# A change to a kernel

A Trainium2 kernel in raw Bass. Each change is traced through the code before it is run; then its result is given, and at the end why.

## The inputs

The reference program's inputs, by name, type and shape:

~~~text
L0_attn_x: float32 [1, 2048, 128]
L0_attn_ln1_w: float32 [128]
L0_attn_mu_r: float32 [128]
L0_attn_mu_k: float32 [128]
L0_attn_mu_v: float32 [128]
L0_attn_mu_w: float32 [128]
L0_attn_mu_g: float32 [128]
L0_attn_Wr: float32 [128, 128]
L0_attn_Wk: float32 [128, 128]
L0_attn_Wv: float32 [128, 128]
L0_attn_Wg: float32 [128, 128]
L0_attn_Wo: float32 [128, 128]
L0_attn_w0: float32 [128]
L0_attn_wA: float32 [128, 64]
L0_attn_wB: float32 [64, 128]
L0_attn_u: float32 [16, 8]
L0_attn_gn_w: float32 [16, 8]
L0_attn_gn_b: float32 [16, 8]
L0_attn_ln2_w: float32 [128]
L0_attn_ffn_w1: float32 [128, 512]
L0_attn_ffn_w2: float32 [512, 128]
L0_ffn_w_switch: float32 [128, 8]
L0_ffn_b_switch: float32 [8]
L0_ffn_w1: float32 [8, 128, 512]
L0_ffn_b1: float32 [8, 512]
L0_ffn_w2: float32 [8, 512, 128]
L0_ffn_b2: float32 [8, 128]
L0_c: float32 [1, 128]
L0_wmod: float32 [128, 768]
L1_attn_in_proj_w: float32 [512, 128]
L1_attn_conv_w: float32 [256, 1, 4]
L1_attn_conv_b: float32 [256]
L1_attn_x_proj_w: float32 [296, 256]
L1_attn_dt_proj_w: float32 [256, 8]
L1_attn_dt_proj_b: float32 [256]
L1_attn_A_log: float32 [256, 16]
L1_attn_D_param: float32 [256]
L1_attn_out_proj_w: float32 [128, 256]
L1_ffn_gate_w: float32 [16, 128]
L1_ffn_expert_bias: float32 [16]
L1_ffn_w_gate: float32 [16, 128, 128]
L1_ffn_w_up: float32 [16, 128, 128]
L1_ffn_w_down: float32 [16, 128, 128]
L1_ffn_shared_gate_w: float32 [128, 128]
L1_ffn_shared_up_w: float32 [128, 128]
L1_ffn_shared_down_w: float32 [128, 128]
L1_c: float32 [1, 128]
L1_wmod: float32 [128, 768]
~~~

## The kernel

This version passes the check below. Parts that the changes do not touch are left out, as marked.

~~~python
import itertools
from contextlib import ExitStack
import concourse.bass as bass
from concourse import mybir
P = 128
T = 2048
N = 512
NCH = T // N
WD_AT = 38600
ARENA_W = WD_AT + 3 * 17 * P
NT = T // P
H, DK = 16, 8
# ... lines 13 to 19 left out
NS = 16
DI = 2
KC = 4
DTR = 8
E1, TOPK = 16, 8
NQ = NCH * NS
TURNS = NCH * (E1 + 1)
LAG = 4
LAST = NCH - 1
SIDE_STEPS = {"y_copy": ["y_copy_0", "y_copy_1"], "gated": ["gated_0", "gated_1"], "rsF": ["lnF", "rsF"], "turned": ["g_turned"]}
def chain(engine, names, first=NS):
# ... lines 31 to 36 left out
SIDE_AT = {
# ... lines 38 to 44 left out
    "dve": by_turn(chain("dve", [(10, "normF")]), [(NQ + 5, "gated", LAST), (NQ + 9, "x_mamba", LAST), (NQ + 15, "normF", LAST)],
                   [(start + k // pace, f"gating{k}", i) for i, (start, pace) in enumerate(((28, 1), (NQ + 1, 4), (NQ + 6, 1), (NQ + 20, 1))) for k in range(4)]),
    "pool": by_turn(chain("pool", [(1, "gated"), (7, "x_mamba"), (12, "x_lo")]), [(NQ + 20, "x_lo", LAST)]),
}
def side_names(name, i):
    if name.startswith("gating"):
        return G_LAST if name[-1] == "0" and i == LAST else G_STEPS[int(name[-1])]
    if name == "g_act" and i < LAST:
# ... lines 53 to 56 left out
TAKEN = -2.7182817e38
LAG_E = 3
W_SLOTS = 8
# ... lines 60 to 65 stand in the diff
           10: [("z0", 2)], 11: [("z1", 2)], 12: [("z0", 3)], 13: [("z1", 3)], 14: [("z0", 1)], 15: [("z1", 1)]}
GATE_ACT = {1: ("gate", 0, 1), 2: ("gate", 1, 1), 3: ("gate", 0, 2), 5: ("gate", 1, 2), 7: ("gate", 0, 3), 9: ("gate", 1, 3),
            10: ("z", 0, 2), 11: ("z", 1, 2), 12: ("z", 0, 3), 13: ("z", 1, 3), 14: ("z", 0, 1), 15: ("z", 1, 1)}
STEP_POOL = {4: ("dtg_0", 1), 6: ("dtg_1", 1), 8: ("du_0", 1), 10: ("du_1", 1), 12: ("z0_full", 2), 14: ("z1_full", 2), 15: ("z0_full", 3), 16: ("z1_full", 3),
             17: ("dtg_0", 2), 20: ("dtg_1", 2), 21: ("du_0", 2), 24: ("du_1", 2), 25: ("z0_full", 1), 28: ("z1_full", 1),
             29: ("dtg_0", 3), 32: ("dtg_1", 3), 36: ("du_0", 3), 40: ("du_1", 3)}
MID_AT, LO_AT = {0: 1, 1: 2, 2: 3}, {3: 1, 5: 2, 7: 3}
# ... lines 73 to 79 stand in the diff
CST = {"head_sum": P, "gn_mean": P, "gn_centre": P, "reduce": 2 * 32, "spread": DK * P}
CSTB = {"iota": E0 * CAP, "tri": P, "ones": P, "rank": NT * E0, "seg": NT * E0, "iota_p": E0, "b_switch": NT * E0,
        "w_switch": E0, "b1": E0 * NF, "b2": E0 * P}
WC = {"diag": DI * P, "in": 2 * DI * P, "xp": DI * (DI * P + 3 * 2 * NS + 3 * DTR), "dtp": DI * P, "out": DI * P, "gate": E1, "g_bias": NT // NCH * E1}
BC3 = 3 * 2 * NS
XPW = DI * P + 3 * 2 * NS + 3 * DTR
DT3 = slice(BC3, BC3 + 3 * DTR)
# ... lines 87 to 112 left out
def one(*steps):
    return [(s, 0) for s in steps]
def sequences():
    pe, act, dve, pool = [], [], [], []
    engines = {"pe": pe, "act": act, "dve": dve, "pool": pool}
# ... lines 118 to 218 left out
    raw, sp = (lambda i: [("bc_hi", i), ("dt_hi", i)]), (lambda i: [("sp_0", i), ("sp_1", i)])
# ... lines 220 to 227 left out
    add(dve, [("kept_x", 0), ("kept_x", 1)], sums(0), places(3), one("xb_zero"), [("kept_x", 2)], sums(1), norm_e(0), [("kept_x", 3)], sums(2), norm_e(1), sums(3), conv(0, 0), norm_e(2), conv(1, 0), norm_e(3),
        conv(0, 1), conv(1, 1), one("dt_w"), conv(0, 2), rest(0), conv(1, 2), conv(0, 3), rest(1), conv(1, 3), one("a_neg", "st_zero"), rest(2), [("bc_hi", LAST), ("bc_r1", LAST), ("dt_hi", LAST), ("dt_parts", LAST)],
# ... lines 230 to 234 left out
    def y_names(q):
        j, y = divmod(q - LAG, NS)
        return ([("Du1", 2)] if (j, y) == (2, 0) else []) + [(f"y{y}_{c}", j) for c in range(DI)]
    for q in range(NQ + TURNS + LAG_E):
        i, n = divmod(q, NS)
        m = q - NQ
# ... lines 241 to 250 stand in the diff
                pe += [("Du0", 0), ("Du1", 0)]
        else:
# ... lines 253 to 257 left out
        elif LAG <= q < NQ + LAG - 1:
            pe += y_names(q + (m > 0))
        if m >= LAG_E:
            pe.append((f"hd{(m - LAG_E) % (E1 + 1)}", (m - LAG_E) // (E1 + 1)))
# ... lines 262 to 265 left out
        if q in GATE_ACT:
            kind, c, j = GATE_ACT[q]
# ... lines 268 to 289 left out
        if 0 <= m < TURNS:
            dve += [(f"hh{e}", mi)] + ([(f"hw{e}", mi)] if e < E1 else [])
            pool.append((f"h_lo{e}", mi))
            if mi and e == LAG_E + 1:
                dve.append(("x_out", mi - 1))
    dve.append(("x_out", NCH - 1))
# ... lines 296 to 299 left out
R_STEPS = ["r_logit", "r_max", "r_hit", "r_rank", "r_best", "r_oh", "r_shift", "r_base", "r_cum", "r_pos", "r_own", "r_place", "r_slot", "r_kept"]
SCALE_STEPS = {3: "r_sum", 4: "r_recip", 5: "r_prob", 6: "r_pmax", 7: "r_precip", 8: "r_scale"}
# ... lines 302 to 308 stand in the diff
    ALU = mybir.AluOpType
    ACT = mybir.ActivationFunctionType
# ... lines 311 to 320 left out
    with ctx:
        def sb(name, shape, dt=f32):
            return ctx.enter_context(nc.sbuf_tensor(name, shape, dt))
        def sem(name):
            return ctx.enter_context(nc.semaphore(name))
        vec_loaded, core_loaded, wmod_loaded, cst_loaded, wa_loaded, cstb_loaded, wb_loaded, wc_loaded, out_stored = map(
            sem, ["vec_loaded", "core_loaded", "wmod_loaded", "cst_loaded", "wa_loaded", "cstb_loaded", "wb_loaded", "wc_loaded", "out_stored"])
        x_loaded = [sem(f"x_loaded{i}") for i in range(NCH)]
        rows = nc.dram_tensor("weight_rows", (NCH * E1, N), f32, kind="Internal").ap()
        rows_kept = sem("rows_kept")
# ... lines 331 to 336 stand in the diff
        order = {e: list(steps) for e, steps in SEQ.items()}
        def upto(step, i=0):
            engine, n = count[step, i]
            return finished[engine], n
        def done(step, i=0):
            engine, n = count[step, i]
            assert order[engine].pop(0) == (step, i), (step, i)
            return finished[engine], 1
        def turn(step, q):
            return upto(step.format(q % NS), q // NS)
# ... lines 347 to 352 left out
        X = sb("x", [P, T])
        vec = sb("vec", [P, len(VEC)])
        core = sb("core", [P, core_n])
# ... lines 356 to 364 stand in the diff
            pass
        def over_arena(name, at, n, dt):
# ... lines 367 to 370 left out
        def col(name):
            k = VEC.index(name)
            return vec[:, k:k + 1]
# ... lines 374 to 391 left out
        SV = T + 1
        S = area(0, DK * SV).rearrange("p (v t) -> p v t", v=DK)
# ... lines 394 to 419 left out
        place_at = (4100, WD_AT - E0 * N - 104, DK * SV + 3 * T)
# ... lines 421 to 438 left out
        te_at, xbp_at, wide_at = 8200, 12296, 16400
# ... lines 440 to 446 left out
        at = wide_at
        U, Z, DTG, DU = (area(at + j * DI * T, DI * T).rearrange("p (c t) -> p c t", c=DI) for j in range(4))
        at += 4 * DI * T
        ring = lambda buf, s: buf.rearrange("p (s t) -> p s t", s=s)
        CBR = ring(area(at, C_RING * N), C_RING)
        DBU = ring(area(at + C_RING * N, DBU_RING * N), DBU_RING)
        assert at + (C_RING + DBU_RING) * N <= WD_AT
# ... lines 454 to 457 left out
        assert raw_at + 2 * WD_STEP * P <= wide_at
        PRC = ring(area(prc_at, PR_RING * N), PR_RING)
# ... lines 460 to 466 stand in the diff
        HD, TF = Z[:, 0, :], Z[:, 1, :]
        x_parts = over_arena("x_parts", wide_at, 2 * T, f32r).rearrange("p (s t) -> p s t", s=2)
# ... lines 469 to 473 left out
        assert at + (2 * H_RING + 2) * N <= wide_at + 4 * DI * T
# ... lines 475 to 492 left out
        def ch(buf, i, off=0):
            return buf[:, i * N + off:(i + 1) * N + off]
        def half(h, i, rows=P):
            return ps[0:rows, (4 * h + i) * N:(4 * h + i + 1) * N]
        def bank(b, lo=0, hi=P):
            return ps[lo:hi, b * N:(b + 1) * N]
# ... lines 499 to 501 left out
        def bcast(col2, e):
            return col2.unsqueeze(2).to_broadcast([P, col2.shape[1], e])
# ... lines 504 to 507 left out
        def _(sp):
            sp.dma_start(core[:], core_in).then_inc(core_loaded, 16)
            for i in range(NCH):
                sp.dma_start(ch(X, i), ch(X_in, i)).then_inc(x_loaded[i], 16)
                if i == 0:
                    sp.dma_start(vec[:], vec_in).then_inc(vec_loaded, 16)
            sp.dma_start(wmod, wmod_in).then_inc(wmod_loaded, 16)
# ... lines 515 to 521 stand in the diff
            sp.dma_start(cstB, cstB_in).then_inc(cstb_loaded, 16)
            sp.dma_start(w1B, wB1_in).then_inc(wb_loaded, 16)
            sp.dma_start(w2B, wB2_in).then_inc(wb_loaded, 16)
            for k, (row, dst, landed) in enumerate((("slot_row", SLB, slots_loaded), ("scale_row", SCB, scales_loaded))):
                sp.wait_ge(*upto(row))
                sp.dma_start(token_rows[k].rearrange("c (t p) -> (c t) p", p=P), TOKEN_ROW[k]).then_inc(token_kept, 16)
# ... lines 528 to 538 stand in the diff
            def weight_row(i, e):
                r = i * E1 + e
                if e == 0:
                    sp.wait_ge(*upto("g_turned", i))
                    sp.dma_start(rows[i * E1:(i + 1) * E1, :], WT[i]).then_inc(rows_kept, 16)
                    sp.wait_ge(rows_kept, 16 * (i + 1))
                if r == 0:
                    sp.wait_ge(*upto("w_lo", WD_PARTS - 1))
                elif r == 3:
                    sp.wait_ge(*upto(f"sc{NS - 1}_1", NCH - 1))
                if r >= W_SLOTS:
                    sp.wait_ge(*upto(f"hw{(r - W_SLOTS) % E1}", (r - W_SLOTS) // E1))
                sp.dma_start(ROW[r % W_SLOTS], rows[i * E1 + e:i * E1 + e + 1, :].partition_broadcast(P)).then_inc(row_loaded[r % W_SLOTS], 16)
# ... lines 552 to 557 left out
            sp.wait_ge(out_stored, 16 * NCH)
        @block.tensor
        def _(pe):
# ... lines 561 to 602 left out
            def gn_var(i):
                pe.wait_ge(*upto("gn_sq", i))
                pe.wait_ge(*(column("scan{}", (2 * DK - 1) if i == 0 else NR - 1) if i % 2 == 0 else upto("o", LAST - 1 + i // 2)))
# ... lines 606 to 673 left out
            for i in range(NCH + 1):
# ... lines 675 to 682 left out
                if i == 1:
                    pe.wait_ge(*upto("f_x_hi", LAST))
# ... lines 685 to 701 left out
            def h_turn(t):
                nc.tensor.transpose(ps[:, 4 * N + t * P:4 * N + (t + 1) * P], HB[:, t * P:(t + 1) * P], CORE_("eye")).then_inc(*done("h_turn", t))
# ... lines 704 to 711 left out
            nc.tensor.transpose(bank(1, 0, NT)[:, 2 * P:3 * P], tiny(9), CORE_("eye")).then_inc(*done("slot_turn"))
            for t in range(NT):
                if t == SCALE_AT:
                    pe.wait_ge(*upto("r_scale"))
                    nc.tensor.transpose(bank(2, 0, NT)[:, 2 * P:3 * P], tiny(4), CORE_("eye")).then_inc(*done("scale_turn"))
# ... lines 717 to 771 left out
            combine(2)
            var_e(0)
# ... lines 774 to 780 stand in the diff
            xb(1)
            centre_e(3)
# ... lines 783 to 843 left out
            def y_sum(q):
# ... lines 845 to 847 left out
                for c in range(DI):
                    pe.wait_ge(*upto(f"sc{n}_{c}", i))
                    mm(bank(c + 2 * (i % 2)), CORE_("eye"), PRC[:, (2 * q + c) % PR_RING, :], start=False, stop=(n == NS - 1)).then_inc(*done(f"y{n}_{c}", i))
# ... lines 851 to 880 left out
            def g_turn(i):
# ... lines 882 to 884 left out
                elif i == 1:
                    pe.wait_ge(*upto("gated_1", LAST))
# ... lines 887 to 891 left out
                    last = nc.tensor.transpose(bank(TURN_BANK[i], 0, E1)[:, t * P:(t + 1) * P], WEIGHT(i)[:, t * E1:(t + 1) * E1], CORE_("eye"))
# ... lines 893 to 903 left out
            def down(m):
                i, e = divmod(m, E1 + 1)
                if e == 0:
                    pe.wait_ge(*(upto("x_out", i - 2) if i >= 2 else upto("lnF", LAST) if i else upto("g_w", 1)))
# ... lines 908 to 910 left out
            def gate_product(m):
                i, e = divmod(m, E1 + 1)
# ... lines 913 to 922 stand in the diff
            def up_product(m):
                i, e = divmod(m, E1 + 1)
                pe.wait_ge(*(weighted(m - 2) if m >= 2 else upto(f"st{NS - 1}_{m}", NCH - 1)))
                product(bank(6 + m % 2), 3 * e + 1, [ch(x_parts[:, p, :], i) for p in range(2)], None).then_inc(*done(f"hu{e}", i))
            pe.wait_ge(*upto("sp_1", 1))
            for q in range(NQ):
# ... lines 929 to 938 stand in the diff
                if q == 0:
                    d_u(0, 0)
                    d_u(1, 0)
                side_work(q)
            side_work(NQ)
            gate_product(0)
            y_sum(NQ - LAG)
            gate_product(1)
            y_sum(NQ - LAG + 1)
            up_product(0)
            for m in range(1, TURNS + LAG_E):
                side_work(NQ + m)
# ... lines 951 to 959 left out
        def _(act):
# ... lines 961 to 968 left out
            def rsqrt_of(k, h, buf, eps, waits, i):
# ... lines 970 to 973 left out
                A(ch(buf, i), ch(buf, i), ACT.Exp, scale=-0.5).then_inc(*done(f"rs{k}", i))
# ... lines 975 to 977 left out
            def evict(step, h, dst, func, waits, rows=P, scale=1.0):
                for i in range(NCH):
                    for w in waits:
                        act.wait_ge(*upto(w, i))
                    A(ch(dst, i)[0:rows], half(h, i, rows), func, scale=scale).then_inc(*done(step, i))
            nc.scalar.preload_act_table_set("natural_log_exp_and_others")
            act.wait_ge(vec_loaded, 16)
            A(mtmp[:, 0:2], vec[:, VEC.index("c0"):VEC.index("c1") + 1], ACT.Exp, scale=-1.0).then_inc(*done("c_exp"))
# ... lines 986 to 994 left out
            A(spread_r, C("spread"), ACT.Copy).then_inc(*done("spread_r"))
# ... lines 996 to 1000 left out
            def gn_gates(i):
# ... lines 1002 to 1004 left out
                A(ch(V, i), ch(G, i), ACT.Copy, scale=col("gn_b")).then_inc(*done("gn_b_gate", i))
                act.wait_ge(*upto("gn_b_gate", i))
                A(ch(G, i), ch(G, i), ACT.Copy, scale=col("gn_w")).then_inc(*done("gn_w_gate", i))
            def v_hi(i):
                act.wait_ge(*upto("v_copy", i))
                A(ch(v_parts[:, 0, :], i), ch(V, i), ACT.Copy).then_inc(*done("v_hi", i))
            def r_copy(i):
                act.wait_ge(*upto("r", i))
                A(ch(R, i), half(0, i), ACT.Copy).then_inc(*done("r_copy", i))
# ... lines 1014 to 1021 left out
            for i in range(NCH):
                act.wait_ge(*upto("lora_b", i))
                A(ch(DEC, i), half(0, i), ACT.Exp, bias=col("w0")).then_inc(*done("w_exp", i))
                act.wait_ge(*upto("w_exp", i))
                A(ch(DEC, i), ch(DEC, i), ACT.Exp, scale=-1.0).then_inc(*done("decay", i))
# ... lines 1027 to 1059 left out
            def rsqrt_c(i):
                b = bank(VAR_BANK[i])
                act.wait_ge(*upto("msC", i))
                A(b, b, ACT.Ln, bias=col("eps6")).then_inc(*done("lnC", i))
                act.wait_ge(*upto("lnC", i))
                A(b, b, ACT.Exp, scale=-0.5).then_inc(*done("rsC", i))
# ... lines 1066 to 1081 left out
            def f_hi(f, i):
# ... lines 1083 to 1085 left out
                A(f_parts[0][:, f, :], GEL[:, f, :], ACT.Copy).then_inc(*done(f"f_hi{f}", i))
# ... lines 1087 to 1101 left out
            def h_turned(q):
                act.wait_ge(*upto("h_turn", 4 * q + 3))
                A(ch(HT[:, 0, :], q), half(1, q), ACT.Copy).then_inc(*done("h_turned", q))
# ... lines 1105 to 1111 left out
            A(TOKEN_ROW[0], bank(1, 0, NT)[:, 2 * P:3 * P], ACT.Copy).then_inc(*done("slot_row"))
            act.wait_ge(*upto("scale_turn"))
            A(TOKEN_ROW[1], bank(2, 0, NT)[:, 2 * P:3 * P], ACT.Copy).then_inc(*done("scale_row"))
            act.wait_ge(*upto("dispatch", NT - 1))
            A(BUF[:, 0:N], bank(0), ACT.Copy).then_inc(*done("buf0"))
# ... lines 1117 to 1124 left out
            for e in range(E0):
                act.wait_ge(*upto("y_sum", e))
                A(YB[:, 0, e, :], Y32[:, e % 2, :], ACT.Copy).then_inc(*done("y_hi", e))
# ... lines 1128 to 1132 left out
            def xb_copy(i):
                for c in range(DI):
                    act.wait_ge(*upto(f"xb{c}", i))
                    A(XBP[:, c, i * N + 3:(i + 1) * N + 3], half(1 - c, i), ACT.Copy).then_inc(*done(f"xb{c}_copy", i))
                    A(half(1 - c, i), half(1 - c, i), ACT.Identity, scale=col(f"cw{c}_{KC - 1}"), bias=col(f"cb{c}")).then_inc(*done(f"xb{c}_scaled", i))
            def mod_e(i):
                act.wait_ge(*upto("normE", i))
                A(ch(HC, i), ch(HC, i), ACT.Identity, scale=modcol(1, CA), bias=modcol(1, SA)).then_inc(*done("modE", i))
            a0 = VEC.index("A0_0")
            A(ABASE[:], vec[:, a0:a0 + DI * NS], ACT.Exp).then_inc(*done("a_exp"))
            square_of("sqE", half(1, 0), TE, ["centreE"], 0)
            for i in range(NCH):
                rsqrt_of("E", 0, TE, col("eps5"), ["varE"], i)
# ... lines 1146 to 1150 left out
                    mod_e(i)
            nc.scalar.preload_act_table_set("silu_and_others")
# ... lines 1153 to 1159 stand in the diff
                    act.wait_ge(*upto(f"conv{c}_{KC - 2}", i))
                    A(ch(U[:, c, :], i), half(1 - c, i), ACT.Silu).then_inc(*done(f"u{c}", i))
# ... lines 1162 to 1164 left out
            def bc_mid(i):
                act.wait_ge(*upto("bc_r1", i))
                A(ch(BC, i)[0:64], ch(R1, i)[0:64], ACT.Copy).then_inc(*done("bc_mid", i))
            def gate_tanh(c, i):
                act.wait_ge(*upto(f"gate{c}", i))
                A(ch(DTG[:, c, :], i), half(c, 0) if i == 0 else bank(2 + c), ACT.Tanh, scale=0.5).then_inc(*done(f"gate{c}_tanh", i))
                if i:
                    act.wait_ge(*upto(f"gate{c}_tanh", i))
                    A(ch(DTG[:, c, :], i), ch(DTG[:, c, :], i), ACT.Identity, bias=col("two")).then_inc(*done(f"gate{c}_two", i))
            def softplus(i):
                for c in range(DI):
                    act.wait_ge(*upto(f"dt{c}", i))
                    A(step_size(c, i), half(c, i), ACT.Softplus, bias=col(f"dt_b{c}")).then_inc(*done(f"sp_{c}", i))
            def z_parts(c, i):
                act.wait_ge(*upto(f"z{c}", i))
                A(ZT[c, i], bank(2 + c), ACT.Tanh, scale=0.5).then_inc(*done(f"z{c}_tanh", i))
                A(ch(Z[:, c, :], i), bank(2 + c), ACT.Copy, scale=0.5).then_inc(*done(f"z{c}_half", i))
# ... lines 1182 to 1188 stand in the diff
            u(1)
            xb_copy(3)
# ... lines 1191 to 1206 left out
            def rs_f(i):
# ... lines 1208 to 1210 left out
                A(ch(TF, i), bank(2 * (i % 2)), ACT.Ln, bias=col("eps5")).then_inc(*done("lnF", i))
                act.wait_ge(*upto("lnF", i))
                A(ch(TF, i), ch(TF, i), ACT.Exp, scale=-0.5).then_inc(*done("rsF", i))
                if i == NCH - 1:
                    nc.scalar.preload_act_table_set("silu_and_others")
            def y_copy(i):
                for c in range(DI):
                    act.wait_ge(*upto(f"y{NS - 1}_{c}", i))
                    A(ch(U[:, c, :], i), bank(c + 2 * (i % 2)), ACT.Copy).then_inc(*done(f"y_copy_{c}", i))
            def gam(i):
                act.wait_ge(*upto("m_out", i))
                A(GAM(i), bank(2 * (i % 2)), ACT.Copy, scale=modcol(1, GA)).then_inc(*done("gam", i))
            def mod_f(i):
                act.wait_ge(*upto("normF", i))
                A(ch(HD, i), ch(HD, i), ACT.Identity, scale=modcol(1, CB), bias=modcol(1, SB_)).then_inc(*done("modF", i))
            def g_act(i):
                act.wait_ge(*upto("g_router", i))
                if i < LAST:
                    A(scores(i, 0), scores(i, 1), ACT.Exp, scale=-1.0).then_inc(*done("g_act", i))
                    act.wait_ge(*upto("g_act", i))
                    A(scores(i, 1), scores(i, 0), ACT.Identity, bias=col("one")).then_inc(*done("g_one", i))
                else:
                    A(scores(i, 0), scores(i, 1), ACT.Tanh, scale=0.5).then_inc(*done("g_act", i))
            def x_hi(i):
                act.wait_ge(*upto("modF", i))
                A(ch(x_parts[:, 0, :], i), ch(HD, i), ACT.Copy).then_inc(*done("x_hi", i))
# ... lines 1237 to 1250 stand in the diff
                        act.wait_ge(*turn(f"st{{}}_{c}", q - 1))
                    if n == 0:
# ... lines 1253 to 1260 stand in the diff
                act.wait_ge(wd_loaded[k], 16)
                if k == 0:
                    act.wait_ge(*upto("bc_lo", LAST))
                A(w_parts[0][:, wd_part(k), :], raw_part(k), ACT.Copy).then_inc(*done("w_hi", k))
            def turned(i):
                act.wait_ge(*upto("g_turn", i))
                if i:
                    act.wait_ge(*upto(f"y{NS - 1}_1", NCH - 1))
                A(WT[i], bank(TURN_BANK[i], 0, E1), ACT.Copy).then_inc(*done("g_turned", i))
            side = {"y_copy": y_copy, "gam": gam, "sqF": sq_f, "rsF": rs_f, "modF": mod_f, "g_act": g_act, "x_hi": x_hi, "turned": turned}
            def side_work(q):
                if q in GATE_ACT:
                    kind, c, i = GATE_ACT[q]
# ... lines 1274 to 1282 left out
            def h_hi(q):
# ... lines 1284 to 1287 left out
                A(HWP[:, 0, q % 4, :], (HW if e < E1 else HH)[:, q % H_RING, :], ACT.Copy).then_inc(*done(f"h_hi{e}", i))
# ... lines 1289 to 1299 left out
        def _(dve):
            tt, ts, stt = nc.vector.tensor_tensor, nc.vector.tensor_scalar, nc.vector.scalar_tensor_tensor
            red = nc.vector.tensor_reduce
            dve.wait_ge(*upto("c_exp"))
            ts(mtmp[:, 2:4], mtmp[:, 0:2], 1.0, None, ALU.add).then_inc(*done("c_one"))
# ... lines 1305 to 1307 left out
            tt(mtmp[:, 4:6], mtmp[:, 0:2], vec[:, VEC.index("c0"):VEC.index("c1") + 1], ALU.mult).then_inc(*done("c_silu"))
            def norm_of(k, h, dst, buf, layer, scale, shift, i):
                dve.wait_ge(*upto(f"rs{k}", i))
                tt(ch(dst, i), half(h, i), ch(buf, i), ALU.mult).then_inc(*done(f"norm{k}", i))
                dve.wait_ge(*upto(f"norm{k}", i))
                ts(ch(dst, i), ch(dst, i), modcol(layer, scale), modcol(layer, shift), ALU.mult, ALU.add).then_inc(*done(f"mod{k}", i))
# ... lines 1314 to 1316 left out
            def norm_a(i):
                dve.wait_ge(*upto("rsA", i))
                tt(ch(HLN, i), half(0, i), ch(T1, i), ALU.mult).then_inc(*done("normA", i))
            def mod_a(i):
                dve.wait_ge(*upto("normA", i))
                ts(ch(HLN, i), ch(HLN, i), modcol(0, CA), modcol(0, SA), ALU.mult, ALU.add).then_inc(*done("modA", i))
            m3 = mod[:].rearrange("p (k s) -> p k s", s=3)
            g3, a3, s3 = (mtmp[:, 8 + 4 * k:12 + 4 * k] for k in range(3))
            def mod_of(layer, copied, plus_one):
# ... lines 1326 to 1328 left out
                ts(m3[:, 2 * layer:2 * layer + 2, 1], m3[:, 2 * layer:2 * layer + 2, 1], 1.0, None, ALU.add).then_inc(*done(plus_one))
# ... lines 1330 to 1339 left out
            ts(g3, m3[:, :, 2], 0.0, None, ALU.is_ge).then_inc(*done("mod_sign"))
            dve.wait_ge(*upto("mod_sign"))
            ts(s3, g3, 2.0, -1.0, ALU.mult, ALU.add).then_inc(*done("mod_sign2"))
            stt(a3, m3[:, :, 2], -1.0, m3[:, :, 2], ALU.mult, ALU.max).then_inc(*done("mod_abs"))
            dve.wait_ge(*upto("mod_abs"))
            ts(a3, a3, GATE_FLOOR, None, ALU.max).then_inc(*done("mod_floor"))
            dve.wait_ge(*upto("mod_floor"))
            tt(m3[:, :, 2], s3, a3, ALU.mult).then_inc(*done("mod_gate"))
            dve.wait_ge(*upto("mod_gate"))
            dve.wait_ge(*upto("h1_zero"))
            def norm_b(i):
                dve.wait_ge(*upto("rsB", i))
                stt(ch(H1, i, 1), ch(HLN, i), col("ln1_w"), ch(T2, i), ALU.mult, ALU.mult).then_inc(*done("normB", i))
# ... lines 1353 to 1500 left out
            for t in range(NT):
# ... lines 1502 to 1505 left out
                ts(OH1[:, t % 2, :], CB_("iota"), SLOT[:, t:t + 1], None, ALU.is_equal).then_inc(*done("onehot", t))
# ... lines 1507 to 1517 left out
            def place(e, i):
# ... lines 1519 to 1521 left out
                ts(place_of(i)[:, e, :], ch(SLB, i), CB_("iota_p")[:, e:e + 1], None, ALU.is_equal).then_inc(*done(f"place{e}", i))
            e_relu(0)
            for e in range(E0):
                for j in range(3):
                    if j == 2:
# ... lines 1527 to 1529 left out
                        tt(Y32[:, e % 2, :], bank(2 + e % 2)[:, 0:P], CB_("b2")[:, e * P:(e + 1) * P], ALU.add).then_inc(*done("y_sum", e))
# ... lines 1531 to 1534 left out
                tt(YB[:, 1, e, :], Y32[:, e % 2, :], YB[:, 0, e, :].bitcast(f32), ALU.subtract).then_inc(*done("y_lo", e))
# ... lines 1536 to 1538 left out
            def moe_sums(i):
                dve.wait_ge(*upto("kept_x", i))
                dve.wait_ge(*upto(f"combine{E0 - 1}", i))
                tt(ch(HB, i), half(0, i), ch(HB, i), ALU.add).then_inc(*done("moe_sum", i))
# ... lines 1543 to 1545 left out
            def norm_e(i):
                dve.wait_ge(*upto("rsE", i))
                tt(ch(HC, i), half(1, i), ch(TE, i), ALU.mult).then_inc(*done("normE", i))
            def bc_r1(i):
                dve.wait_ge(*upto("bc_hi", i))
                tt(ch(R1, i)[0:BC3], half(1, i, BC3), ch(BC, i), ALU.subtract).then_inc(*done("bc_r1", i))
            def dt_parts(i):
                dve.wait_ge(*upto("dt_hi", i))
                stt(ch(DT_X, i), half(1, i)[DT3], col("x_low")[DT3], ch(DT_HI, i), ALU.mult, ALU.subtract).then_inc(*done("dt_parts", i))
# ... lines 1555 to 1584 left out
            dve.wait_ge(*upto("dt_w_hi"))
            stt(DT_W, WC_("dtp")[DT3], col("w_low")[DT3], DT_WHI, ALU.mult, ALU.subtract).then_inc(*done("dt_w"))
# ... lines 1587 to 1591 left out
            conv(1, 3)
            dve.wait_ge(*upto("a_exp"))
            ts(ABASE[:], ABASE[:], -0.5, None, ALU.mult).then_inc(*done("a_neg"))
# ... lines 1595 to 1601 stand in the diff
            for c in range(DI):
                dve.wait_ge(*upto(f"sp_{c}", 0))
                stt(ch(DTG[:, c, :], 0), ch(DTG[:, c, :], 0), 2.0, step_size(c, 0), ALU.add, ALU.mult).then_inc(*done(f"dtg_{c}", 0))
            def dbu(q):
                i, n = divmod(q, NS)
                dve.wait_ge(*upto(f"b{n}", i))
                if n == 0:
                    dve.wait_ge(*upto("du_1", i))
# ... lines 1610 to 1616 stand in the diff
                stt(ch(X, i), bank(2 * (i % 2)), modcol(1, GA), ch(X, i), ALU.mult, ALU.add).then_inc(*done("x_mamba", i))
            def norm_f(i):
                dve.wait_ge(*upto("rsF", i))
                tt(ch(HD, i), bank(2 * (i % 2) + 1), ch(TF, i), ALU.mult).then_inc(*done("normF", i))
            def gated(i):
                for c in range(DI):
                    dve.wait_ge(*upto(f"y{NS - 1}_{c}", i))
                    tt(ch(U[:, c, :], i), bank(c + 2 * (i % 2)), ch(Z[:, c, :], i), ALU.mult).then_inc(*done(f"gated_{c}", i))
            dbu(0)
            def states(q):
                i, n = divmod(q, NS)
                for c in range(DI):
                    k = 2 * n + c
                    dve.wait_ge(*upto(f"dec{n}_{c}", i))
                    dve.wait_ge(*upto(f"dbu{n}", i))
# ... lines 1632 to 1640 left out
            def gate_score(i):
# ... lines 1642 to 1644 left out
                else:
                    dve.wait_ge(*upto("g_act", i))
                    ts(scores(i, 0), scores(i, 0), 0.5, 0.5, ALU.mult, ALU.add).then_inc(*done("g_half", i))
            def gate_top(i):
                dve.wait_ge(*upto("g_score" if i < LAST else "g_half", i))
                tt(SELECT(i), scores(i, 0), WC_("g_bias"), ALU.add).then_inc(*done("g_sel", i))
# ... lines 1651 to 1681 left out
            for q in range(TURNS):
# ... lines 1683 to 1690 left out
                tt(bank(6 + k) if e < E1 else HH[:, h, :], bank(6 + k), SG[:, k, :], ALU.mult).then_inc(*done(f"hh{e}", i))
                if e < E1:
# ... lines 1693 to 1695 left out
                    tt(HW[:, h, :], bank(6 + k), ROW[r % W_SLOTS], ALU.mult).then_inc(*done(f"hw{e}", i))
# ... lines 1697 to 1700 left out
        def _(pool):
# ... lines 1702 to 1749 left out
            def bc_lo(i):
                pool.wait_ge(*upto("bc_mid", i))
                nc.gpsimd.tensor_tensor(ch(BC, i)[0:32], ch(R1, i)[0:32], ch(BC, i)[0:32], ALU.subtract).then_inc(*done("bc_lo", i))
# ... lines 1753 to 1755 left out
            def du(c, i):
# ... lines 1757 to 1759 left out
                mul(ch(DU[:, c, :], i), ch(U[:, c, :], i), step_size(c, i)).then_inc(*done(f"du_{c}", i))
# ... lines 1761 to 1772 left out
                nc.gpsimd.tensor_tensor(ch(X, i), GAM(i), ch(X, i), ALU.add).then_inc(*done("x_mamba", i))
            def times_c(q):
# ... lines 1775 to 1781 stand in the diff
            def x_lo(i):
                pool.wait_ge(*upto("x_hi", i))
# ... lines 1784 to 1788 left out
            def carry(q):
                i, n = divmod(q, NS)
# ... lines 1791 to 1820 left out
def kernel(**inputs):
# ... lines 1822 to 1829 left out
    vecs = dict(L0, u=L0["u"].reshape(-1), gn_w=by_value(L0["gn_w"].reshape(-1), 0), gn_b=by_value(L0["gn_b"].reshape(-1), 0),
                c0=a["L0_c"][0], c1=a["L1_c"][0], eps5=np.full(P, 1e-5, np.float32), eps6=np.full(P, 1e-6, np.float32), two=np.full(P, 2, np.float32), one=np.full(P, 1, np.float32))
# ... lines 1832 to 1844 left out
    xp = np.concatenate([gate_c, bc_c, bc_c, bc_c, dt_c, dt_c, dt_c], 2).transpose(1, 0, 2).reshape(P, -1)
    dtp = np.zeros((P, DI * P), np.float32)
    dtp[DT3] = np.tile(M["dt_proj_w"].T, (3, 1))
    diag = np.zeros((P, DI, P), np.float32)
    diag[np.arange(P), :, np.arange(P)] = M["D_param"].reshape(DI, P).T
    wc = {"diag": diag.reshape(P, -1), "in": M["in_proj_w"].T, "xp": xp, "dtp": dtp, "out": M["out_proj_w"].T.reshape(DI, P, P).transpose(1, 0, 2).reshape(P, -1),
# ... lines 1851 to 1853 left out
    wD = np.stack([np.concatenate([F1[n], sh]) for n, sh in zip(["w_gate", "w_up", "w_down"], shared)], 1)
    wD = wD.transpose(3, 0, 1, 2).reshape(P, 3 * (E1 + 1), P)
    for c in range(DI):
        part = slice(c * P, (c + 1) * P)
# ... lines 1858 to 1863 stand in the diff
    vec = np.stack([vecs[n] for n in VEC], 1)
    eye = np.eye(P, dtype=np.float32)
    head_k = np.arange(P) // DK
    head_v = np.arange(P) % H
    gn_mean = (head_v[:, None] == head_v[None]).astype(np.float32) / DK
    reduce = np.zeros((P, 2, 32), np.float32)
    spread = np.zeros((P, DK, P), np.float32)
    for b in range(2):
        reduce[:, b, b * H:(b + 1) * H] = head_k[:, None] == np.arange(H)[None]
    for v in range(DK):
        spread[v * H:(v + 1) * H, v] = np.arange(H)[:, None] == head_k[None]
    c = {"head_sum": head_k[:, None] == head_v[None],
         "gn_mean": gn_mean, "gn_centre": eye - gn_mean, "reduce": reduce.reshape(P, -1), "spread": spread.reshape(P, -1)}
    cst = np.concatenate([c[n].astype(np.float32) for n in CST], 1)
    c = {"centre": eye - 1.0 / P, "mean": np.full((P, P), 1.0 / P), "eye": eye}
    core = np.concatenate([c[n].astype(np.float32) for n in CORE], 1)
    row = lambda v: np.broadcast_to(np.asarray(v, np.float32).reshape(1, -1), (P, np.size(v)))
    experts = np.arange(E0)
    slots = 1 + np.arange(P)[:, None] + CAP * experts[None]
    c = {"iota": row(1 + np.arange(E0 * CAP)), "tri": np.triu(np.ones((P, P))) - 1, "ones": np.ones((P, P)),
         "rank": row(np.tile(E0 - experts, NT)), "seg": row(np.tile(np.arange(NT) > 0, E0)),
         "iota_p": slots, "b_switch": row(np.tile(F0["b_switch"], NT)), "w_switch": F0["w_switch"],
# ... lines 1886 to 1897 stand in the diff
        aps.append(nc.dram_tensor(f"in_{name}", v.shape, mybir.dt.from_np(v.dtype), kind="ExternalInput").ap())
    o = nc.dram_tensor("out_x", (P, T), mybir.dt.float32, kind="ExternalOutput").ap()
    build(nc, *aps, o)
    r = run_bass_kernel_spmd(nc, [{f"in_{k}": v for k, v in arrays.items()}], core_ids=[0])
    return np.ascontiguousarray(r.results[0]["out_x"].T)[None]
~~~

## The check

Each version is built for the chip and then run in the instruction-level simulator with its race detector on. The run must end, and the outputs must be finite and agree with the reference within bounds. A version can fail by a data race, a semaphore race, a deadlock, NaN or inf, wrong values, a read of memory that it has not written, or a refusal by the build. The simulator fills memory that was never written with NaN and refuses most reads of bytes that still belong to an earlier tile. The race detector takes semaphore waits and drains, with what follows from them, as order. Queue order serves between TensorE's matmuls and transposes, except in the row-tile case below; on another engine it does not order a compute instruction's write after an earlier compute instruction's read, whatever the distance. It also counts as data races, when nothing orders them, two engines on one PSUM bank and 32-partition quadrant, reads included; two matmuls from different row tiles of one tiling mode into one bank and quadrant; and two Pool instructions in which different Q7 cores both read or both write the same 16 partitions, the cores being counted from each operand's start partition. A wait on an engine's compute instruction covers its earlier compute instructions. Most reads of SBUF or PSUM bytes last written under another tensor's name are refused, padding included.

## Change 1, to the kernel above

~~~diff
--- before.py
+++ after.py
@@ -60,6 +60,7 @@
 H_RING = 3
 WD_PARTS, WD_STEP = 9, 6
 SPLIT_AT = {18 + 4 * k: k for k in range(WD_PARTS)}
+RAW_AT = {24 + 4 * k: k + 2 for k in range(WD_PARTS - 2)}
 CARRY_TURNS = 2
 GATE_PE = {1: [("gate0", 1)], 2: [("gate1", 1)], 3: [("gate0", 2)], 4: [("gate1a", 2)], 5: [("gate1", 2)],
            6: [("gate0a", 3)], 7: [("gate0", 3)], 8: [("gate1a", 3)], 9: [("gate1", 3)],
@@ -73,7 +74,7 @@
 C_RING, DBU_RING, PR_RING, ST_RING = 4, 6, 2 * LAG, 8
 ROUTE_SCALE = 2.826
 VEC = ["ln1_w", "mu_r", "mu_k", "mu_v", "mu_w", "mu_g", "w0", "u", "gn_w", "gn_b", "ln2_w",
-       "c0", "c1", "eps5", "eps6", "two", "one", "x_low", "x_sign", "w_low", "w_sign",
+       "c0", "c1", "b_rows", "eps5", "eps6", "two", "one", "x_low", "x_sign", "w_low", "w_sign",
        "dt_b0", "dt_b1", "D0", "D1", "cb0", "cb1"] + [f"cw{c}_{j}" for c in range(DI) for j in range(KC)] + \
     [f"A{c}_{n}" for c in range(DI) for n in range(NS)]
 CORE = {"centre": P, "mean": P, "eye": P}
@@ -241,10 +242,10 @@
         mi, e = divmod(m, E1 + 1)
         if q < NQ:
             decs = [(f"dec{n}_0", i), (f"dec{n}_1", i)]
-            act += [(f"c_copy{n}", i)] + decs if q else decs + [("c_copy0", 0)]
+            act += decs
             if q in MID_AT:
                 act.append(("bc_mid", MID_AT[q]))
-            pe += [(f"b{n}", i), (f"c{n}", i)]
+            pe.append((f"b{n}", i))
             if q < LAG:
                 pe += GATE_PE.get(q, [])
             if q == 0:
@@ -302,7 +303,7 @@
 G_STEPS = [["g_score"], ["g_sel"] + [f"g_top{t}" for t in range(NT // NCH)], [f"g_taken{t}" for t in range(NT // NCH)],
            ["g_pick", "g_total", "g_inv", "g_w"]]
 G_LAST = ["g_half"]
-def build(nc, X_in, vec_in, core_in, cst_in, wA_in, wmod_in, cstB_in, wB1_in, wB2_in, wC_in, sel_in, eyeb_in, wD_in, out):
+def build(nc, X_in, vec_in, core_in, cst_in, wA_in, wmod_in, cstB_in, wB1_in, wB2_in, wC_in, sel_in, wD_in, out):
     f32 = mybir.dt.float32
     bf16 = mybir.dt.bfloat16
     f32r = mybir.dt.float32r
@@ -331,6 +332,9 @@
         token_rows = [nc.dram_tensor(name, (NCH, N), f32, kind="Internal").ap() for name in ("slot_rows", "scale_rows")]
         token_kept = sem("token_kept")
         slots_loaded, scales_loaded = ([sem(f"{name}_loaded{i}") for i in range(NCH)] for name in ("slots", "scales"))
+        c_rows = nc.dram_tensor("c_rows", (NQ, N), f32, kind="Internal").ap()
+        c_rows_kept = sem("c_rows_kept")
+        c_loaded = [sem(f"c_loaded{k}") for k in range(C_RING)]
         row_loaded = [sem(f"row_loaded{k}") for k in range(W_SLOTS)]
         wd_loaded = [sem(f"wd_loaded{k}") for k in range(WD_PARTS)]
         finished = {e: sem(f"{e}_done") for e in SEQ}
@@ -356,9 +360,8 @@
         mod = sb("mod", [P, 12])
         mtmp = sb("mtmp", [P, 24])
         wC = sb("wC", [P, wc_n])
-        sel = sb("sel", [96, 2 * NS, P], bf16)
+        sel = sb("sel", [96, NS, P], bf16)
         BC = sb("bc", [96, T], bf16)
-        EYEB = sb("eyeb", [P, P], bf16)
         CARRY = sb("carry", [P, DI * NS])
         ABASE = sb("abase", [P, DI * NS])
         with nc.sbuf_tensor("arena", [P, WD_AT], f32) as ARENA:
@@ -460,7 +463,7 @@
         WRAW = ring(area(raw_at, 2 * WD_STEP * P), 2)
         R1 = area(place_at[0], T)
         DT_HI, DT_X, DT_WHI, DT_W = (over_arena(name, at_k, n, f32r)[DT3] for name, at_k, n in
-                                     (("dt_hi", place_at[0], T), ("dt_x", wide_at + 4 * DI * T, T), ("dt_w_hi", 2780, DI * P), ("dt_w", WD_AT + 3 * T, DI * P)))
+                                     (("dt_hi", place_at[0], T), ("dt_x", wide_at + 4 * DI * T + C_RING * N, T), ("dt_w_hi", 2780, DI * P), ("dt_w", WD_AT + 3 * T, DI * P)))
         SPR0 = area(te_at, DI * N).rearrange("p (c t) -> p c t", c=DI)
         def step_size(c, i):
             return SPR0[:, c, :] if i == 0 else ch(DU[:, c, :], i)
@@ -515,7 +518,6 @@
             sp.dma_start(cst, cst_in).then_inc(cst_loaded, 16)
             sp.dma_start(wA, wA_in).then_inc(wa_loaded, 16)
             sp.dma_start(wC[:], wC_in).then_inc(wc_loaded, 16)
-            sp.dma_start(EYEB[:], eyeb_in).then_inc(wc_loaded, 16)
             sp.dma_start(sel[:], sel_in).then_inc(wc_loaded, 16)
             sp.wait_ge(*upto("prod7", NCH - 1))
             sp.wait_ge(*upto("o", NCH - 1))
@@ -528,11 +530,32 @@
                 sp.wait_ge(token_kept, 16 * (k + 1))
                 for i in range(NCH):
                     sp.dma_start(ch(dst, i), token_rows[k][i:i + 1, :].partition_broadcast(P)).then_inc(landed[i], 16)
-            sp.wait_ge(*upto(f"conv1_{KC - 2}", NCH - 1))
-            for k in range(WD_PARTS):
+            def keep_c_rows(i):
+                sp.wait_ge(*upto("bc_r1", i))
+                sp.dma_start(c_rows[i * NS:(i + 1) * NS, :], ch(R1, i)[NS:2 * NS]).then_inc(c_rows_kept, 16)
+            def c_row(q):
+                i = q // NS
+                if q % NS == 0:
+                    sp.wait_ge(c_rows_kept, 16 * (i + 1))
+                if q >= C_RING:
+                    sp.wait_ge(*turn("sc{}_1", q - C_RING))
+                sp.dma_start(CBR[:, q % C_RING, :], c_rows[q:q + 1, :].partition_broadcast(P)).then_inc(c_loaded[q % C_RING], 16)
+            def raw_weights(k):
                 if k >= 2:
                     sp.wait_ge(*upto("w_lo", k - 2))
                 sp.dma_start(raw_part(k), wD_in[:, wd_part(k), :]).then_inc(wd_loaded[k], 16)
+            keep_c_rows(0)
+            for q in range(C_RING):
+                c_row(q)
+            for i in range(1, NCH):
+                keep_c_rows(i)
+            sp.wait_ge(*upto(f"conv1_{KC - 2}", NCH - 1))
+            raw_weights(0)
+            raw_weights(1)
+            for q in range(C_RING, NQ):
+                c_row(q)
+                if q in RAW_AT:
+                    raw_weights(RAW_AT[q])
             def store(i):
                 sp.wait_ge(*upto("x_out", i))
                 sp.dma_start(out[:, i * N:(i + 1) * N], X[:, i * N:(i + 1) * N]).then_inc(out_stored, 16)
@@ -774,7 +797,7 @@
             centre_e(1)
             combine(3)
             var_e(1)
-            pe.wait_ge(wc_loaded, 48)
+            pe.wait_ge(wc_loaded, 32)
             xb(0)
             centre_e(2)
             var_e(2)
@@ -913,10 +936,8 @@
                 pe.wait_ge(*upto("x_lo", i))
                 if i == 0:
                     pe.wait_ge(*upto("w_lo", part_of(3 * e + 2)))
-                if m == 0:
-                    pe.wait_ge(*upto(f"dbu{NS - 1}", NCH - 1))
-                elif m == 1:
-                    pe.wait_ge(*upto(f"c_copy{NS - 1}", NCH - 1))
+                if m < 2:
+                    pe.wait_ge(*turn("dbu{}", NQ - 2 + m))
                 else:
                     pe.wait_ge(*expert("silu{}", m - 2))
                 product(bank(4 + m % 2), 3 * e, [ch(x_parts[:, p, :], i) for p in range(2)], None).then_inc(*done(f"hg{e}", i))
@@ -929,10 +950,9 @@
                 i, n = divmod(q, NS)
                 if n == 0:
                     pe.wait_ge(*upto("bc_lo", i))
-                for kind, b, last_use, row in ("b", 4, "dbu{}", n), ("c", 5, "c_copy{}", NS + n):
-                    if q:
-                        pe.wait_ge(*turn(last_use, q - 1))
-                    mm(bank(b), sel[:, row, :], BC[:, i * N:(i + 1) * N], start=True, stop=True).then_inc(*done(f"{kind}{n}", i))
+                if q >= 2:
+                    pe.wait_ge(*turn("dbu{}", q - 2))
+                mm(bank(4 + q % 2), sel[:, n, :], BC[:, i * N:(i + 1) * N], start=True, stop=True).then_inc(*done(f"b{n}", i))
                 if q >= LAG:
                     y_sum(q - LAG)
                 gates(q)
@@ -1153,7 +1173,7 @@
             mod_e(3)
             def proj_out(i):
                 act.wait_ge(*upto("bc", i))
-                A(ch(BC, i), half(1, i, BC3), ACT.Copy).then_inc(*done("bc_hi", i))
+                A(ch(BC, i), half(1, i, BC3), ACT.Copy, scale=col("b_rows")[0:BC3]).then_inc(*done("bc_hi", i))
                 A(ch(DT_HI, i), half(1, i)[DT3], ACT.Copy, scale=col("x_sign")[DT3]).then_inc(*done("dt_hi", i))
             def u(i):
                 for c in range(DI):
@@ -1182,7 +1202,7 @@
                 act.wait_ge(*upto(f"z{c}_tanh", i))
                 A(ZT[c, i], ZT[c, i], ACT.Identity, bias=col("one")).then_inc(*done(f"z{c}_one", i))
             u(0)
-            act.wait_ge(wc_loaded, 48)
+            act.wait_ge(wc_loaded, 32)
             A(DT_WHI, WC_("dtp")[DT3], ACT.Copy, scale=col("w_sign")[DT3]).then_inc(*done("dt_w_hi"))
             xb_copy(2)
             proj_out(0)
@@ -1237,14 +1257,7 @@
             act.wait_ge(*upto("a_neg"))
             def decays(q):
                 i, n = divmod(q, NS)
-                def c_copy():
-                    act.wait_ge(*upto(f"c{n}", i))
-                    if q >= C_RING:
-                        act.wait_ge(*turn("sc{}_1", q - C_RING))
-                    A(CBR[:, q % C_RING, :], bank(5), ACT.Copy).then_inc(*done(f"c_copy{n}", i))
-                if q:
-                    c_copy()
-                else:
+                if q == 0:
                     act.wait_ge(*upto("sp_1", LAST))
                 for c in range(DI):
                     if q:
@@ -1253,8 +1266,6 @@
                         act.wait_ge(*upto(f"dtg_{c}", i))
                     A(bank(6 + c), ch(DTG[:, c, :], i), ACT.Exp,
                       scale=ABASE[:, c * NS + n:c * NS + n + 1]).then_inc(*done(f"dec{n}_{c}", i))
-                if q == 0:
-                    c_copy()
                 if q in MID_AT:
                     bc_mid(MID_AT[q])
             def split(k):
@@ -1595,7 +1606,7 @@
             nc.vector.memset(CARRY[:], 0.0).then_inc(*done("st_zero"))
             rest(2)
             dve.wait_ge(*upto("bc", LAST))
-            nc.vector.tensor_copy(ch(BC, LAST), half(1, LAST, BC3)).then_inc(*done("bc_hi", LAST))
+            ts(ch(BC, LAST), half(1, LAST, BC3), col("b_rows")[0:BC3], None, ALU.mult).then_inc(*done("bc_hi", LAST))
             bc_r1(LAST)
             ts(ch(DT_HI, LAST), half(1, LAST)[DT3], col("x_sign")[DT3], None, ALU.mult).then_inc(*done("dt_hi", LAST))
             dt_parts(LAST)
@@ -1610,7 +1621,7 @@
                 if q >= DBU_RING // DI:
                     dve.wait_ge(*turn("st{}_1", q - DBU_RING // DI))
                 a = (DI * q) % DBU_RING
-                tt(DBU[:, a:a + DI, :], bank(4).unsqueeze(1).to_broadcast([P, DI, N]), DU[:, :, i * N:(i + 1) * N],
+                tt(DBU[:, a:a + DI, :], bank(4 + q % 2).unsqueeze(1).to_broadcast([P, DI, N]), DU[:, :, i * N:(i + 1) * N],
                    ALU.mult).then_inc(*done(f"dbu{n}", i))
             def x_mamba(i):
                 dve.wait_ge(*upto("m_out", i))
@@ -1775,7 +1786,7 @@
                 i, n = divmod(q, NS)
                 for c in range(DI):
                     pool.wait_ge(*upto(f"st{n}_{c}", i))
-                    pool.wait_ge(*upto(f"c_copy{n}", i))
+                    pool.wait_ge(c_loaded[q % C_RING], 16 * (q // C_RING + 1))
                     if q >= LAG:
                         pool.wait_ge(*turn(f"y{{}}_{c}", q - LAG))
                     mul(PRC[:, (2 * q + c) % PR_RING, :], ST[:, (2 * q + c) % ST_RING, :], CBR[:, q % C_RING, :]).then_inc(*done(f"sc{n}_{c}", i))
@@ -1858,6 +1869,7 @@
         vecs.update({f"dt_b{c}": M["dt_proj_b"][part], f"D{c}": M["D_param"][part], f"cb{c}": M["conv_b"][part]})
         vecs.update({f"cw{c}_{j}": M["conv_w"][part, 0, j] for j in range(KC)})
         vecs.update({f"A{c}_{n}": M["A_log"][part, n] for n in range(NS)})
+    vecs["b_rows"] = (np.arange(P) // NS % 2 == 0).astype(np.float32)
     for name, part in ("x", 1), ("w", 2):
         low = (np.arange(P) - BC3) // DTR == part
         vecs.update({f"{name}_low": low.astype(np.float32), f"{name}_sign": np.where(low, 1, -1).astype(np.float32)})
@@ -1886,12 +1898,12 @@
          "b1": F0["b1"].reshape(E0, NF, P).transpose(2, 0, 1).reshape(P, -1), "b2": row(F0["b2"].reshape(-1))}
     cstB = np.concatenate([c[n].astype(np.float32) for n in CSTB], 1)
     bf = mybir.dt.np(mybir.dt.bfloat16)
-    sel = np.zeros((3, 2 * NS, 2 * NS, P), np.float32)
-    sel[:, np.arange(2 * NS), np.arange(2 * NS)] = 1
-    sel = sel.reshape(96, 2 * NS, P).astype(bf)
+    sel = np.zeros((3, 2 * NS, NS, P), np.float32)
+    sel[:, np.arange(NS), np.arange(NS)] = 1
+    sel = sel.reshape(96, NS, P).astype(bf)
     nc = bacc.Bacc("TRN2", target_bir_lowering=False, num_devices=1)
     arrays = {"x": x, "vec": vec, "core": core, "cst": cst, "wA": wA, "wmod": wmod, "cstB": cstB, "wB1": w1B, "wB2": w2B, "wC": wC,
-              "sel": sel, "eyeb": eye.astype(bf), "wD": wD}
+              "sel": sel, "wD": wD}
     aps = []
     for name, v in arrays.items():
         arrays[name] = v = np.ascontiguousarray(v)
~~~

### Trace

1. Hunks in order.
- `RAW_AT`: q 24, 28, ..., 48 mapped to weight parts 2..8. `VEC` gains `b_rows`.
- SEQ: `c_copy` leaves ACT and `c{n}` leaves PE.
- `build` loses `eyeb_in`. New DRAM `c_rows` (64 × 512), new semaphores `c_rows_kept` and `c_loaded[0..3]`.
- `sel` shrinks to 16 selectors and `EYEB` goes. `DT_X` moves up by `C_RING * N` = 2048 columns.
- SP: `keep_c_rows`, `c_row` and `raw_weights` are interleaved.
- PE: `wc_loaded` wait 48 becomes 32; the `gate_product` wait changes; `b` alternates banks 4 and 5.
- ACT: `bc_hi` scaled by `b_rows`, copies removed. DVE: `bc_hi` for LAST scaled, `dbu` reads `bank(4 + q % 2)`.
- Pool: `times_c` waits `c_loaded`. Host: `b_rows`, smaller `sel`, inputs trimmed.

2. Values. `b_rows` is 1 on partitions 0-15, 32-47, 64-79 and 0 on 16-31, 48-63, 80-95. Thus BC's C rows become 0, and `bc_r1` leaves the unsplit C in R1 rows 16..31. `ch(R1, i)[NS:2 * NS]` is exactly those rows. `bc_mid` and `bc_lo` later put finite numbers in BC's C rows, but `sel` is 1 only at indices 0..15 of each group of 32, so they meet zeros. `col("b_rows")[0:BC3]` is [96,1], legal for ACT scale and for a DVE scalar. Values close.

3. `wc_loaded`: two DMAs remain (wC, sel), 32 in all. Both waits ask the full total, so neither can be met early.

4. PSUM. b at q=0 writes bank 4, q=1 bank 5, q=2 bank 4 after `dbu` 0, q=63 bank 5 after `dbu` 61. `dbu` q reads `bank(4 + q % 2)`, the same parity. `gate_product(0)` goes to bank 4 after `dbu` 62 (even, bank 4); m=1 to bank 5 after `dbu` 63. Could q=1 meet an old reader of bank 5? The former c at q=0 also wrote bank 5 with no reader wait of its own, behind `pe.wait_ge(*upto("sp_1", 1))`, whose step evicts `half(1, 1)`, which is bank 5; the ACT order before it is partly left out. The write now comes one trip later under the same waits, so nothing is removed there.

5. Removed ACT waits. `c_copy` carried the wait on `c{n}` and on `sc{}_1` of q-4. The second moves to SP: `sp.wait_ge(*turn("sc{}_1", q - C_RING))`. For q=4, sc of q=0 must be done before slot 0 is refilled. `c_loaded[0]` then reaches 32, and Pool at q=4 waits 16·(1+1)=32. At q=63, slot 3, the wait is 256, the sixteenth load. Each refill follows a Pool instruction that waited for the previous load, so one DMA per `c_loaded` is in flight.

6. Arena. CBR is 32784..34832, now written early, after `bc_r1` of chunk 0. `DT_X` at the old place would have been overwritten; its move puts it at 34832..36880, inside the DBU ring (34832..37904). `dbu(0)` writes there after waiting on `b0` and `du_1`. PE work before `b0` is covered by that wait; the `dt` lines are left out, but PE's `sp_1` wait for chunk 1 puts those of chunks 0 and 1 earlier, and those of chunks 2 and 3 likely come before `b0` too. The third placement buffer near `WD_AT - E0 * N - 104` is read by `combine`, which PE issues (`combine(3)`) before `xb(0)` and hence before `bc`; `bc_r1(0)` inherits that order.

7. SP order and deadlock. Chunk 0 is kept, rows 0..3 loaded, chunks 1..3 kept, raw parts 0 and 1, then rows 4..63. Part 2 at q=24 waits `w_lo` 0, whose split is at q=18. SP there has loaded row 24, so Pool can run through 24. The Pool position of `w_lo` is left out. No cycle shows in the printed lines.

8. `c_rows_kept`. Each `keep_c_rows(i)` does `.then_inc(c_rows_kept, 16)`. Chunk 0 is kept and `c_row(0)` waits 16 with only that DMA outstanding: sound. Then `for i in range(1, NCH): keep_c_rows(i)` issues three DMAs. Between them SP waits only on `bc_r1` of the next chunk, a DVE result that depends on no completion of these `c_rows` DMAs. No wait on `c_rows_kept` separates them.

9. Does `c_row(16)` then know that chunk 1 landed? It runs `sp.wait_ge(c_rows_kept, 32)` while increments from chunks 1, 2 and 3 may all be coming. Value 16 is reached already; the next 16 can come from chunk 2 or 3, or from a mixture. The Trainium skill's DMA page states that completion is not FIFO per issuing engine, and that two in-flight DMAs on one semaphore let a wait pass before the earlier one has landed. So 32 does not name chunk 1.

10. Is there another order? The waits between q=4 and q=16 are on `sc{}_1`, which follow loads of rows 0..11 only, all from chunk 0. `raw_weights` waits for nothing about `c_rows`. At q=32 the wait for 48 has the same defect; only q=48, wanting 64, is the full total. By contrast `rows_kept` and `token_kept` are each waited for right after their DMA. The fault stands on every schedule as an unordered set of increments; time makes actual stale data unlikely.

11. A second consequence: the DRAM read of rows 16.. against the chunk-1 write has only that ambiguous wait. Also `keep_c_rows(LAST)` reads R1, while `w_hi` for k=0 waits only `bc_lo` of LAST, suggesting weight parts reuse R1. The addresses of `w_parts` are left out, so this remains open.

12. Weighing. Arithmetic, banks, ring reuse and the `DT_X` move hold. The certain fault is the shared `c_rows_kept` with three DMAs in flight and intermediate waits at 32 and 48. The detector would be expected to report a wait that different increments can meet; a data race on `c_rows` or R1 comes second. Forecast: a semaphore race.

Verdict before the run: it fails with a semaphore race (chance of passing: 23 in 100).

### Result

The version passed the check. It also gave the right result on a Trainium2 chip.

## Why change 1 passed

A near version failed with a data race:

~~~text
RaceCondition: Single-core race (core 0)
WRITE(arena) without proper synchronization with prior op WRITE(dt_x) which is DVE instruction #301, but this WRITE is only synchronized with DVE instructions through #300. The current op is SDMA packets on HWDGE queue of SP (qSPDynamicHW) engines 0,1,2,3,4,5,6,7,8,9,10,11,12,13,14,15 (#25 on engine 0).
[cut]
~~~

From that version to this one:

~~~diff
--- before.py
+++ after.py
@@ -464,5 +464,5 @@
         R1 = area(place_at[0], T)
         DT_HI, DT_X, DT_WHI, DT_W = (over_arena(name, at_k, n, f32r)[DT3] for name, at_k, n in
-                                     (("dt_hi", place_at[0], T), ("dt_x", wide_at + 4 * DI * T, T), ("dt_w_hi", 2780, DI * P), ("dt_w", WD_AT + 3 * T, DI * P)))
+                                     (("dt_hi", place_at[0], T), ("dt_x", wide_at + 4 * DI * T + C_RING * N, T), ("dt_w_hi", 2780, DI * P), ("dt_w", WD_AT + 3 * T, DI * P)))
         SPR0 = area(te_at, DI * N).rearrange("p (c t) -> p c t", c=DI)
         def step_size(c, i):
~~~

The easiest place to break was CBR, which SP now fills as soon as `bc_r1` of chunk 0 is done. With `wide_at` = 16400, CBR starts at 16400 + 16384 = 32784, where `dt_x` lay in the near version. SP's last DVE wait before `c_row(0)` is `upto("bc_r1", i)` with i = 0. `dt_parts(0)` writes chunk 0 of `DT_X`, which is ring slot 0. Likely `bc_r1(0)` is DVE #300 and `dt_parts(0)` is #301, since the message says that the SP DMA is ordered only through #300. `+ C_RING * N` moves `DT_X` to 34832..36880, clear of CBR and inside the DBU ring, whose writer `dbu` first waits on `b{n}`.

The shared `c_rows_kept` holds too. In `c_row(15)`, SP waits on `sc` of row 11, and Pool ran that after `c_loaded[3]` reached 48. Row 11's load was issued after all three keeps. The keeps move 16 rows and the load 128 partitions, so by the Trainium skill's DMA page each uses 16 engines, and a semaphore increment lands after every earlier write of its engine. All 64 increments have therefore landed before the wait for 32. That the checker credits this is inferred from the pass.

The trace in hindsight. Step 10 counted rightly that the waits "follow loads of rows 0..11 only, all from chunk 0", but its conclusions that the fault stands on every schedule and that the wait at q=32 has the same defect are false. It looked at which rows were read and not at when the loads were issued. Rows 4 and later are queued after `keep_c_rows(3)`, and `sp.wait_ge(*turn("sc{}_1", q - C_RING))` leads through Pool's `c_loaded` wait to their full counts. At the wait for 32 the chain reaches row 11, because `c_row(16)` waits on `sc` of row 12 only afterwards. Step 9 used the page's warning about shared semaphores without its strongly ordered increment; the case of a later k = 1 DMA does not arise with 16 engines on both sides.

The same chain orders what step 11 called an "ambiguous wait". The strongly ordered increment closes what that step left open: `w_hi` does not wait only on `bc_lo` but also for `wd_loaded[k]`, whose DMA was issued after the keeps. Step 12's "certain" fault does not exist. Step 6 saw the `DT_X` move rightly but miscalled `WD_AT - E0 * N - 104` the third placement buffer; it is the second entry of `place_at`.

To carry over. When several DMAs from one issuing engine share a semaphore with intermediate waits and each uses all 16 SDMA engines, check whether a later DMA of that issuing engine, also on all 16, has already been waited for in full, through other engines too. When a ring is filled earlier, check each older name on its bytes against the new writer's waits.
